# A change to a kernel

A Trainium2 kernel in Tile. Each change is traced through the code before it is run; then its result is given, and at the end why.

## The inputs

From the reference program:

~~~python
kernel_name = 'mk_seq_postln_d2_jaxref_r8_2a2c57'
~~~

The reference program's inputs, by name, type and shape:

~~~text
L0_attn_hidden_size: float32 [4, 256, 512]
L0_attn_Wq_c: float32 [192, 512]
L0_attn_bq_c: float32 [192]
L0_attn_Wq_up: float32 [6144, 192]
L0_attn_bq_up: float32 [6144]
L0_attn_Wkv_c: float32 [128, 512]
L0_attn_bkv_c: float32 [128]
L0_attn_Wkv_up: float32 [8192, 64]
L0_attn_bkv_up: float32 [8192]
L0_attn_Wo: float32 [512, 128]
L0_attn_bo: float32 [512]
L0_ffn_gate_wq: int32 [1376, 512]
L0_ffn_up_wq: int32 [1376, 512]
L0_ffn_down_wq: int32 [512, 1376]
L0_ffn_gate_scale: float32 [1376]
L0_ffn_up_scale: float32 [1376]
L0_ffn_down_scale: float32 [512]
L1_attn_wq: float32 [512, 6144]
L1_attn_wkv: float32 [512, 8256]
L1_attn_wo: float32 [4096, 512]
L1_ffn_W: float32 [512, 512]
L1_ffn_b: float32 [512]
L1_ffn_Wq: float32 [256, 512]
L1_ffn_Wk: float32 [256, 512]
L1_ffn_A: float32 [8, 16, 512]
L1_ffn_Bm: float32 [8, 512, 16]
~~~

## The kernel

This version passes the check below. Parts that the changes do not touch are left out, as marked.

~~~python
import math
from contextlib import ExitStack, contextmanager
import concourse.bass as bass
import concourse.tile as tile
from concourse import mybir
from concourse._compat import with_exitstack
from concourse.masks import make_identity
F32 = mybir.dt.float32
I32 = mybir.dt.int32
AF = mybir.ActivationFunctionType
ALU = mybir.AluOpType
AX = mybir.AxisListType
PSUM = bass.MemoryType.PSUM
P = 128
B, S, D = 4, 256, 512
N = B * S
NT = N // P
DC = D // P
NH = 32
GH = 4
NG = NH // GH
DN, DR, DV = 128, 64, 128
RQ, RKV = 192, 64
I = 1376
NI = -(-I // P)
NI2 = NI // 2
IL = I - 2 * NI2 * P
IW = [2 * P] * NI2 + [IL]
E, DK, R = 8, 32, 16
EPS = 1e-5
NEG = -1e30
QSCALE = 1.0 / math.sqrt(DN + DR)
@with_exitstack
def tile_decoder2(ctx: ExitStack, tc: tile.TileContext, a: dict, out: bass.AP):
    nc = tc.nc
    const = ctx.enter_context(tc.tile_pool(name="const", bufs=1))
    small = ctx.enter_context(tc.tile_pool(name="small", bufs=4))
    ps = {}
    @contextmanager
    def banks(name, **bufs):
        with tc.tile_pool(name=name, bufs=1, space=PSUM) as pool:
            ps["pool"], ps["bufs"] = pool, bufs
            yield
    def bank(tag, shape=(P, 512)):
        return ps["pool"].tile(list(shape), F32, tag=tag, name=f"ps_{tag}", bufs=ps["bufs"][tag])
    def wload(tag, shape, src):
        t = wts.tile(shape, F32, tag=tag, name=f"w_{tag}")
        nc.sync.dma_start(out=t, in_=src)
        return t
    def mm(o, pairs):
        for i, (l, r) in enumerate(pairs):
            nc.tensor.matmul(o, l, r, start=(i == 0), stop=(i == len(pairs) - 1))
    ident = const.tile([P, P], F32, name="ident")
    make_identity(nc, ident)
    mask = const.tile([P, 2, P], F32, name="mask")
# ... lines 56 to 60 left out
    dram = ctx.enter_context(tc.tile_pool(name="dram", bufs=1, space=bass.MemoryType.DRAM))
    xd = dram.tile([P, NT, D], F32, name="xd")
    attd = [dram.tile([P, GH, N], F32, name=f"attd{g}") for g in range(NG)]
    NV = NG // 2
    qd = [[dram.tile([P, 7, n, DN], F32, name=f"qd{n}_{g}") for n in (4, 3)] for g in range(NG)]
    vw = [[dram.tile([P, 7, 2, n, DV], F32, name=f"vw{n}_{g}") for n in (4, 3)] for g in range(NV)]
    vd = [dram.tile([P, NT, GH * DV], F32, name=f"vd{g}") for g in range(NG)]
    x = const.tile([P, NT, D], F32, name="x")
    xT = const.tile([P, DC, N], F32, name="xT")
    gsc = const.tile([P, NI], F32, name="gsc")
    usc = const.tile([P, NI], F32, name="usc")
    def layernorm(t, scalar=False):
        xt = x[:, t, :]
        if scalar:
            sq = small.tile([P, D], F32, name="sq", bufs=1)
            s1 = small.tile([P, 1], F32, name="s1")
            nc.scalar.activation(sq, xt, AF.Copy, accum_out=s1)
            nmean = small.tile([P, 1], F32, name="nmean")
            nc.vector.tensor_scalar(nmean, s1, -1.0 / D, None, ALU.mult)
            s2 = small.tile([P, 1], F32, name="s2")
            nc.scalar.activation(sq, xt, AF.Square, bias=nmean, accum_out=s2)
            ve = small.tile([P, 1], F32, name="ve")
            nc.vector.tensor_scalar(ve, s2, 1.0 / D, EPS, ALU.mult, ALU.add)
            sd = small.tile([P, 1], F32, name="sd")
            nc.scalar.activation(sd, ve, AF.Sqrt)
            rs = small.tile([P, 1], F32, name="rs")
            nc.vector.reciprocal(rs, sd)
            nmr = small.tile([P, 1], F32, name="nmr")
# ... lines 89 to 91 left out
        st = small.tile([P, 6], F32, name="st")
        nc.vector.bn_stats(st, xt)
        mv = small.tile([P, 2], F32, name="mv")
        nc.vector.bn_aggr(mv, st)
        ve = small.tile([P, 1], F32, name="ve")
        nc.vector.tensor_scalar(ve, mv[:, 1:2], EPS, None, ALU.add)
        sd = small.tile([P, 1], F32, name="sd")
        nc.scalar.activation(sd, ve, AF.Sqrt)
        rs = small.tile([P, 1], F32, name="rs")
        nc.vector.reciprocal(rs, sd)
        nc.vector.tensor_scalar(xt, xt, mv[:, 0:1], rs, ALU.subtract, ALU.mult)
    def turned(t, copy=nc.vector.tensor_copy):
        tp = bank("t", (P, DC, P))
        for d in range(DC):
            nc.tensor.transpose(tp[:, d, :], x[:, t, d * P:(d + 1) * P], ident)
        copy(xT[:, :, t * P:(t + 1) * P], tp)
    cmb = ctx.enter_context(tc.tile_pool(name="cmb", bufs=2))
    def combinations(eng, c, l11, l12, l21, l22):
        s2, s3, s4 = c
        eng.tensor_tensor(s3, l11, l21, ALU.subtract)
        eng.tensor_tensor(l21, l21, l22, ALU.add)
        eng.tensor_tensor(s2, l21, l11, ALU.subtract)
        eng.tensor_tensor(s4, l12, s2, ALU.subtract)
        return (l11, s2, l12, s3, l21, l22, s4)
    def thirds(c):
        return [c[:, i] for i in range(3)]
    def left(w, c):
        n = GH * DN // 2
        return combinations(nc.gpsimd, c, w[:, 0:2, :n], w[:, 2:4, :n], w[:, 0:2, n:], w[:, 2:4, n:])
    def inner_left(b, c):
        return combinations(nc.gpsimd, c, b[:, 0, :DN], b[:, 1, :DN], b[:, 0, DN:], b[:, 1, DN:])
    OUTER = ((2, 0), (1, 4), (3, 6), (5,))
    NP = NH // 2
    FP = 2
    ps0 = ExitStack()
    ps0.enter_context(banks("ps0", p=2, s=3, t=2, o=1))
    with tc.tile_pool(name="l0", bufs=1) as l0, tc.tile_pool(name="l0b", bufs=2) as l0b:
        wkn = l0.tile([P, NH, RKV + 1], F32, name="wkn")
        wma = l0.tile([P, P + 1, NH], F32, name="wma")
        wmb = l0.tile([P, P + 1, NP], F32, name="wmb")
        wmc = l0.tile([P, NP, 2], F32, name="wmc")
        qb = l0.tile([P, NH], F32, name="qb")
        bqn = l0.tile([P, NH], F32, name="bqn")
        wqc = l0.tile([P, DC, 2 * P], F32, name="wqc")
        wkvc = l0.tile([P, DC, DR + RKV], F32, name="wkvc")
        cb = l0.tile([P, 3], F32, name="cb")
        wvl = l0.tile([P, NP, DV], F32, name="wvl")
        bv = l0.tile([P, NH], F32, name="bv")
        wo0 = l0.tile([P, D], F32, name="wo0")
        bo = l0.tile([P, D], F32, name="bo")
        qcT = l0.tile([P, 2, N], F32, name="qcT")
        kT = l0.tile([P, N], F32, name="kT")
        cN = l0.tile([P, NT, RKV], F32, name="cN")
        def load_qn(g):
            t = l0b.tile([P, GH, RQ], F32, tag="wqn", name="wqn", bufs=NG)
            nc.sync.dma_start(out=t, in_=a["wqn"][:, g * GH:(g + 1) * GH, :])
            return t
        for c in range(DC):
            nc.scalar.dma_start(out=wqc[:, c, :], in_=a["wqc"][:, c, :])
            nc.scalar.dma_start(out=wkvc[:, c, :], in_=a["wkvc"][:, c, :])
# ... lines 152 to 171 left out
        same = l0b.tile([P, P], F32, tag="pT0", name="same")
        nc.gpsimd.memset(same, QSCALE)
        outs = [(bank("pst"[m]), hf, m) for hf in range(2) for m in range(3)]
        for c in range(DC):
            for pj, hf, m in outs:
                lhs = wkvc[:, c, :] if m == 2 else wqc[:, c, m * P:(m + 1) * P]
                nc.tensor.matmul(pj, lhs, xT[:, c, bass.ts(hf, 512)], start=(c == 0), stop=(c == DC - 1))
        for pj, hf, m in outs:
            cols = bass.ts(hf, 512)
# ... lines 181 to 198 left out
        bc = l0.tile([P, NH], F32, name="bc")
        def bias(h0, h1):
            n = h1 - h0
            wb = l0b.tile([P, n, RKV + 1], F32, tag="pT1", name="wb")
# ... lines 203 to 207 left out
            own = l0b.tile([P, n, RKV], F32, tag="pr", name="own", bufs=3)
# ... lines 209 to 223 left out
        def q_units(j):
# ... lines 225 to 228 left out
            def upper(hf):
                for n, h in enumerate(heads):
                    if hf == 0:
                        qh[h] = l0b.tile([P, N], F32, tag=f"qh{n}", name=f"qh{h}")
                    acc[n] = bank("p")
                    nc.tensor.matmul(
                        acc[n], wma[:, 1:, h], qcT[:, 0, bass.ts(hf, 512)], start=True, stop=False,
                    )
            def lower(hf):
                cols = bass.ts(hf, 512)
                for n, h in enumerate(heads):
                    half = slice(n * RKV, (n + 1) * RKV)
                    nc.tensor.matmul(
                        acc[n], wmb[half, 1:, j], qcT[half, 1, cols], start=False, stop=True,
                    )
                for n, h in enumerate(heads):
                    nc.scalar.activation(
                        qh[h][:, cols], acc[n], AF.Identity, bias=qb[:, h:h + 1], scale=QSCALE
                    )
# ... lines 248 to 250 left out
        beta = l0.tile([P, NT, NH], F32, name="beta")
        bT = l0b.tile([P, N], F32, tag="pc", name="bT", bufs=2 * FP)
# ... lines 253 to 266 left out
        oacc = l0.tile([P, N], F32, name="oacc")
        def scores0(j, b):
# ... lines 269 to 275 left out
            nmx = small.tile([P, 2, 2], F32, name="nmx")
# ... lines 277 to 279 left out
            nmb = small.tile([P, 2, 2], F32, name="nmb")
            nc.vector.tensor_tensor(nmb, nmx, be, ALU.subtract)
            bias = small.tile([P, 2, 2], F32, name="ebias")
            nc.vector.tensor_tensor(bias, nmb, be, ALU.add)
            pr = l0b.tile([P, 2, 2, S], F32, tag="pr", name="pr", bufs=3)
            sm = small.tile([P, 2, 2], F32, name="sm")
# ... lines 286 to 292 left out
        def softmax0(pr, sm):
            rc = small.tile([P, 2, 2], F32, name="rc")
            for i in range(2):
                nc.vector.reciprocal(rc[:, i, :], sm[:, i, :])
                for qt in range(2):
                    prs = pr[:, i, qt, :]
                    if i and qt:
                        nc.scalar.activation(prs, prs, AF.Copy, scale=rc[:, i, qt:qt + 1])
                    else:
                        nc.vector.tensor_scalar(prs, prs, rc[:, i, qt:qt + 1], None, ALU.mult)
            return pr
        def transposes0(pr):
            pTs = []
            for i in range(2):
# ... lines 307 to 312 left out
                pT = l0b.tile([P, 2, S], F32, tag=f"pT{i}", name=f"pT{i}")
# ... lines 314 to 317 left out
        def output0(j, b, pTs):
            if j not in pc:
                pc[j] = l0b.tile([P, N], F32, tag="pc", name=f"pc{j}", bufs=2 * FP)
            po = bank("o", (P, S))
            for kt in range(2):
                for i in range(2):
                    nc.tensor.matmul(
                        po[i * RKV:(i + 1) * RKV, :], cN[:, 2 * b + kt, :], pTs[i][:, kt, :],
                        start=(kt == 0), stop=(kt == 1),
                    )
            nc.scalar.copy(pc[j][:, bass.ts(b, S)], po)
        def value_unit(j0, hf):
            cols = bass.ts(hf, 512)
            pj = bank("s")
            mm(pj, [(wvl[:, j, :], pc[j][:, cols]) for j in range(j0, j0 + FP)])
            if j0 == 0:
                nc.vector.tensor_scalar(oacc[:, cols], pj, bvs, None, ALU.add)
            else:
                nc.vector.tensor_tensor(oacc[:, cols], pj, oacc[:, cols], ALU.add)
        def first_weights(name):
            t = cmb.tile([P, DC, IL + 2 * P], F32, tag="c", name=f"f0{name}")
            for c, out in ((NI2, t[:, :, :IL]), (0, t[:, :, IL:])):
                w, c0 = IW[c], c * DC * 2 * P
                for d in range(0, DC, 2):
                    wi = l0b.tile([P, 2, w], I32, tag="wqn", name="wi0", bufs=NG)
# ... lines 343 to 346 left out
            cf = cmb.tile([P, 3, 2, P], F32, tag="cc", name=f"c0{name}")
# ... lines 348 to 350 left out
        def prepare(src, db, dc):
            w = l0b.tile([P, DC, GH * DN], F32, tag="ws", name="ws")
            nc.sync.dma_start(out=w, in_=src)
            outer = left(w, [
                l0b.tile([P, 2, 2 * DN], F32, tag="wqn", name="ws1", bufs=NG) for _ in range(3)
            ])
            for p, pair in enumerate(OUTER):
                c = l0b.tile([P, 2, 3, DN], F32, tag="wqn", name="ws2", bufs=NG)
                for e, i in enumerate(pair):
# ... lines 360 to 362 left out
                    )
                nc.sync.dma_start(out=dc[:, 2 * p:2 * p + len(pair)], in_=c[:, :len(pair)])
        jobs = [(a["wv1"][2 * g + s], *(t[:, :, s] for t in vw[g])) for g in (3, 2, 1, 0) for s in range(2)]
        jobs += [(a["wq1"][g], *qd[g]) for g in range(NG)]
        pending, flush = [], []
        for j in range(NP):
# ... lines 369 to 375 left out
            for b in range(B):
                pr, sm = scores0(j, b)
                now = pending.pop(0) if len(pending) == 2 else None
                if now:
                    pTs = transposes0(now[2])
# ... lines 381 to 404 left out
    wts = ctx.enter_context(tc.tile_pool(name="wts", bufs=2))
    class Stored:
        def __init__(self, tiles, paired):
            self.tiles, self.paired, self.inner = tiles, paired, {}
        def get(self, p):
            pair = OUTER[p] if self.paired else OUTER[p // 2][p % 2:p % 2 + 1]
            bc = []
            for tag, n, src in (("qb", 4, self.tiles[0]), ("qc", 3, self.tiles[1])):
                t = wts.tile([P, 2, n, DN], F32, tag=tag, name=tag, bufs=3)
                if self.paired:
                    nc.sync.dma_start(out=t[:, :len(pair)], in_=src[:, 2 * p:2 * p + len(pair)])
                else:
                    nc.sync.dma_start(out=t, in_=src[:, p])
                bc.append(t)
            for e, i in enumerate(pair):
                b, c = ([t[:, e, k] if self.paired else t[:, :, k] for k in range(n)] for t, n in zip(bc, (4, 3)))
                self.inner[i] = (b[0], c[0], b[2], c[1], b[1], b[3], c[2])
    Q = 2 * P
    HN = N // 2
    x2 = {i: wts.tile([P, 4, Q], F32, tag=f"x2{i}", name=f"x2{i}", bufs=1) for i in (2, 0)}
    right, inner = {}, {}
    def xblock(k, m):
        return xT[:, 2 * k:2 * k + 2, m * HN:(m + 1) * HN]
    right[0], right[2], right[4], right[6] = xblock(0, 0), xblock(1, 0), xblock(0, 1), xblock(1, 1)
    def blocks2(i, eng=nc.vector):
        def xb(k, m):
            return right[i][:, k, m * Q:(m + 1) * Q]
        t1, t2, t3, t4 = (x2[i][:, n] for n in range(4))
        eng.tensor_tensor(t1, xb(0, 1), xb(0, 0), ALU.subtract)
        eng.tensor_tensor(t2, xb(1, 1), t1, ALU.subtract)
        eng.tensor_tensor(t3, xb(1, 1), xb(0, 1), ALU.subtract)
        eng.tensor_tensor(t4, xb(1, 0), t2, ALU.subtract)
        inner[i] = (xb(0, 0), t2, xb(1, 0), t3, t1, t4, xb(1, 1))
    with tc.tile_pool(name="f0", bufs=1) as f0:
        dsc = f0.tile([P, D], F32, name="dsc")
        nc.sync.dma_start(out=dsc, in_=a["rows"][:, 1, :])
        hT = f0.tile([P, NI, N], F32, name="hT")
        wd = f0.tile([P, NI, D], F32, name="wd")
        t2d = f0.tile([P, NI2, Q], F32, name="t2d")
        t3d = f0.tile([P, NI2, Q], F32, name="t3d")
        t4d = f0.tile([P, NI2, Q], F32, name="t4d")
        hd = f0.tile([P, 4, P], F32, name="hd")
        def load_wd(c):
            w = min(P, I - c * P)
            wi = wts.tile([P, D], I32, tag="qb", name="wid", bufs=3)
            nc.sync.dma_start(out=wi[:w], in_=a["wd"][c * P:c * P + w, :])
            nc.gpsimd.tensor_copy(wd[:w, c, :], wi[:w])
            nc.gpsimd.tensor_tensor(wd[:w, c, :], wd[:w, c, :], dsc[:w], ALU.mult)
        def minus(eng, out, l, r):
            eng.tensor_tensor(out, l, r, ALU.subtract)
        with tc.tile_pool(name="f0w", bufs=3) as f0w:
            def load_gu(name, c):
                w, c0 = IW[c], c * DC * 2 * P
                wi = wts.tile([P, DC, w], I32, tag="qb", name=f"wi{name}", bufs=3)
                nc.sync.dma_start(
                    out=wi, in_=a[name][:, c0:c0 + DC * w].rearrange("p (d i) -> p d i", d=DC)
                )
                wf = f0w.tile([P, DC, w], F32, tag="w", name=f"f{name}")
                for d in range(0, DC, 2):
                    nc.gpsimd.tensor_copy(wf[:, d:d + 2], wi[:, d:d + 2])
                l11, l12 = wf[:, 0:2, 0:P], wf[:, 2:4, 0:P]
                l21, l22 = wf[:, 0:2, P:], wf[:, 2:4, P:]
                cf = f0w.tile([P, 4, 2, P], F32, tag="c", name=f"c{name}")
# ... lines 468 to 473 left out
            def last_chunk(hf):
                cols = bass.ts(hf, 512)
                pg = bank("p")
                mm(pg[:IL], [(wl[0][:, d, :], xT[:, d, cols]) for d in range(DC)])
                pu = bank("s")
                mm(pu[:IL], [(wl[1][:, d, :], xT[:, d, cols]) for d in range(DC)])
                h = hT[:IL, NI - 1, cols]
                nc.scalar.activation(h, pg[:IL], AF.Silu, scale=gsc[:IL, NI - 1:NI])
                nc.vector.scalar_tensor_tensor(h, pu[:IL], usc[:IL, NI - 1:NI], h, ALU.mult, ALU.mult)
            def input_blocks(hf):
                def xb(k, m):
                    c0 = (2 * hf + m) * Q
                    return xT[:, 2 * k:2 * k + 2, c0:c0 + Q]
                t = f0.tile([P, 3, 2, Q], F32, name=f"xc{hf}")
                t2, t3, t4 = (t[:, i] for i in range(3))
                t1 = xb(0, 1)
                minus(nc.vector, t3, xb(1, 1), t1)
                minus(nc.vector, t1, t1, xb(0, 0))
                minus(nc.vector, t2, xb(1, 1), t1)
                minus(nc.vector, t4, xb(1, 0), t2)
                return (xb(0, 0), t2, xb(1, 0), t3, t1, t4, xb(1, 1))
            def products(lhs, rhs, dst):
                banks_of = {}
                def product(i, tag, first):
                    if first:
                        banks_of[tag] = bank(tag, (P, Q))
                    for k in range(2):
                        nc.tensor.matmul(
                            banks_of[tag], lhs[i][:, k, :], rhs[i][:, k, :],
                            start=first and k == 0, stop=k == 1, skip_group_check=True,
                        )
                    return banks_of[tag]
                def plus(o, acc, other):
                    nc.vector.tensor_tensor(o, acc, other, ALU.add)
                p1 = f0w.tile([P, Q], F32, tag="p1", name="p1", bufs=2)
# ... lines 509 to 520 left out
            for c in range(NI2):
# ... lines 522 to 526 left out
                for hf in range(2):
                    quarters = [slice((2 * hf + m) * Q, (2 * hf + m + 1) * Q) for m in range(2)]
                    cols = bass.ts(hf, 512)
                    up = f0w.tile([P, 2, 512], F32, tag="up", name="up", bufs=1)
# ... lines 531 to 540 left out
            def wblock(k, n):
                return wd[:, k * NI2:(k + 1) * NI2, n * Q:(n + 1) * Q]
# ... lines 543 to 548 left out
        pv = [Stored(vw[g], False) for g in range(NV)]
        vorder = [(3, 0), (3, 1), (2, 0), (2, 1)]
        vorder += [(g, p) for g in (3, 2, 1, 0) for p in range(7) if (g, p) not in vorder]
        with tc.tile_pool(name="f0d", bufs=2) as f0d:
            def sums(tt):
                def hb(k, m):
                    return hT[:, k * NI2:(k + 1) * NI2, (2 * tt + m) * P:(2 * tt + m + 1) * P]
                c = f0d.tile([P, 4, NI2, P], F32, name="sh")
# ... lines 557 to 566 left out
            def down(tt, lhs, last):
                banks_of = {}
                def product(i, tag, first, extra=None):
                    if first:
                        banks_of[tag] = bank(tag, (P, Q))
                    acc = banks_of[tag]
                    for k in range(NI2):
                        nc.tensor.matmul(
                            acc, lhs[i][:, k, :], rightd[i][:, k, :],
                            start=first and k == 0, stop=extra is None and k == NI2 - 1,
                            skip_group_check=True,
                        )
# ... lines 579 to 587 left out
                p1 = f0d.tile([P, Q], F32, name="p1d")
                def plus(o, acc):
                    nc.vector.tensor_tensor(o, acc, o, ALU.add)
# ... lines 591 to 603 left out
            for tt in range(NT // 2):
# ... lines 605 to 608 left out
                if tt == NT // 2 - 2:
                    for g, p in vorder[:3]:
                        pv[g].get(p)
                for m in range(2):
# ... lines 613 to 618 left out
                    blocks2(2)
                    blocks2(0)
    ps0.close()
    NSLOT = 3 * GH
    with banks("ps1", b0=1, b1=1, b2=1, s=2, t=2, o=1), \
            tc.tile_pool(name="l1", bufs=2) as l1, tc.tile_pool(name="l1x", bufs=1) as l1x:
        qn, kn, v = {}, {}, {}
        x2o = l1x.tile([P, 5 * GH, Q], F32, tag="x2o", name="x2")
        x2.update({i: x2o[:, 4 * n:4 * n + 4] for n, i in enumerate((1, 4, 3, 6, 5))})
        def xcomb(i, l, r):
            if i not in right:
                right[i] = l1x.tile([P, 2, HN], F32, tag=f"t{i}", name=f"t{i}")
            nc.vector.tensor_tensor(right[i], l, r, ALU.subtract)
        def input_blocks2():
            for t in (NT - 2, NT - 1):
                turned(t, nc.scalar.copy)
            xcomb(3, xblock(1, 1), xblock(0, 1))
            xcomb(4, xblock(0, 1), xblock(0, 0))
            xcomb(1, xblock(1, 1), right[4])
            blocks2(1)
            blocks2(4)
            xcomb(5, xblock(1, 0), right[1])
            for i in (3, 6, 5):
                blocks2(i, nc.gpsimd)
        def seven(multiply, shape, dst, scale=1.0, tags=("b0", "b1", "b2"), hold="p1", bufs=2):
            st, o = {}, {}
            b0, b1, b2 = tags
            def product(i, tag, first):
                if first:
                    st[tag] = bank(tag, (P, *shape))
                multiply(i, st[tag], first)
                return st[tag]
            def copy(key, acc):
                nc.scalar.activation(o[key], acc, AF.Copy, scale=scale)
            def plus(key, acc, other):
                nc.vector.scalar_tensor_tensor(o[key], acc, scale, o[other], ALU.mult, ALU.add)
            def first():
                o[None] = l1.tile([P, *shape], F32, tag=hold, name="p1", bufs=bufs)
                o.update({(n, m): dst(n, m) for n in range(2) for m in range(2)})
                copy(None, product(0, b0, True))
            return [
                first,
                lambda: plus((0, 1), product(1, b1, True), None),
                lambda: plus((1, 1), product(4, b2, True), None),
                lambda: copy((0, 0), product(2, b0, False)),
                lambda: plus((1, 1), product(3, b1, False), (1, 1)),
                lambda: plus((0, 1), product(6, b2, False), (0, 1)),
                lambda: plus((1, 0), product(5, b1, False), None),
            ]
        free, where = list(range(NSLOT)), {}
        def slot(key, shape=(P, N)):
            where[key] = free.pop(0)
            return l1.tile(list(shape), F32, tag=f"s{where[key]}", name=f"slot_{key}", bufs=1)
        class Weights:
            def __init__(self, src):
                self.src, self.inner = src, {}
            def load(self, slots=False):
                if slots:
                    self.w = [l1.tile([P, 2, D], F32, tag=f"s{n}", name="ws", bufs=1) for n in slots]
                    for k in range(2):
                        nc.sync.dma_start(out=self.w[k], in_=self.src[:, 2 * k:2 * k + 2])
                else:
                    w = l1.tile([P, DC, GH * DN], F32, tag="w", name="w", bufs=1)
                    nc.sync.dma_start(out=w, in_=self.src)
                    self.w = [w[:, 2 * k:2 * k + 2] for k in range(2)]
                    self.whole = w
            def combine(self):
                self.left = left(self.whole, thirds(cmb.tile([P, 3, 2, 2 * DN], F32, tag="c", name="c")))
            def get(self, p):
                c = cmb.tile([P, 2, 3, DN], F32, tag="cc", name="cc")
                for e, i in enumerate(OUTER[p]):
                    self.inner[i] = inner_left(self.left[i], thirds(c[:, e]))
        turn = [0]
        def tags_next():
            turn[0] += 1
            return ("b0", "b1", "b2") if turn[0] % 2 else ("b0", "b2", "b1")
        def woven(units):
            flat = [u for us in units for u in us]
            for n in range(1, len(units)):
                k = sum(len(us) for us in units[:n])
                flat[k - 1], flat[k] = flat[k], flat[k - 1]
            return flat
        def stages_qk(pr, g, store, scale):
            parts = {}
            def units_of(p):
                pair = OUTER[p]
                def multiply(k, acc, first):
                    for e, i in enumerate(pair):
                        nc.tensor.matmul(
                            acc[:, e, :], pr.inner[i][k], inner[i][k],
                            start=first and e == 0, stop=True, skip_group_check=True,
                        )
                def dst(n, m):
                    if p == 0:
                        return store[GH * g + n].rearrange("p (t m c) -> p m t c", t=2, m=2)[:, m]
                    return parts[p][:, 2 * n + m].rearrange("p (e c) -> p e c", e=2)[:, :len(pair)]
                def add(out, l, r):
                    for n in range(2):
                        def c(row, col):
                            h = store[GH * g + 2 * row + n][:, col * HN:(col + 1) * HN]
                            return h.rearrange("p (m c) -> p m c", m=2)
                        rr = c(*r) if isinstance(r, tuple) else parts[p].rearrange(
                            "p s (e c) -> p s e c", e=2)[:, 2 * n:2 * n + 2, pair.index(r)]
                        eng = nc.vector if g == 0 and n == 0 else nc.gpsimd
                        eng.tensor_tensor(c(*out), c(*l), rr, ALU.add)
                def begin():
                    if p == 0:
                        for n in range(GH):
                            store[GH * g + n] = slot((store is qn, GH * g + n))
                    else:
                        parts[p] = x[:, 4 * (p % 2):4 * (p % 2) + 4, :]
                def end():
                    if p == 0:
                        add((0, 0), (0, 0), (0, 1))
                    elif p == 1:
                        add((0, 1), (0, 1), 1)
                        add((1, 1), (0, 1), 4)
                    elif p == 2:
                        add((1, 0), (0, 1), 3)
                        add((0, 1), (1, 1), 6)
                        add((1, 1), (1, 1), 3)
                    else:
                        add((1, 0), (1, 0), 5)
                us = seven(multiply, (len(pair), Q), dst, scale, tags_next())
                us[0] = lambda u=us[0]: (begin(), u())
                us[-1] = lambda u=us[-1]: (u(), end())
                return [(u, len(pair)) for u in us]
            return [dict(units=units_of(p), ahead=lambda p=p: pr.get(p)) for p in range(len(OUTER))]
        def stages_v(g):
            pr, heads, st = pv[g], (2 * g, 2 * g + 1), {}
            def block(i=None):
                if i is None:
                    i = turnx[0] = (turnx[0] + 1) % 4
                    if i < 2:
                        return [x[:, 4 * i + 2 * k:4 * i + 2 * k + 2, :] for k in range(2)]
                    i += 2
                return [
                    l1.tile([P, 2, GH * DV], F32, tag=f"s{2 * i + k}", name="vb", bufs=1) for k in range(2)
                ]
            def result(n, m):
                if (n, m) not in st:
                    if g % 2:
                        st[n, m] = block(2 * n + m)
                    else:
                        h = heads[n]
                        if h not in v:
                            v[h] = l1.tile([P, NT, GH * DV], F32, tag="v", name=f"v{h}")
                        for mm in range(2):
                            st[n, mm] = [v[h][:, 4 * mm + 2 * k:4 * mm + 2 * k + 2, :] for k in range(2)]
                return st[n, m]
            def add(out, l, r):
                for k in range(2):
                    for t in range(2):
                        eng = nc.vector if k and t else nc.gpsimd
                        eng.tensor_tensor(out[k][:, t], l[k][:, t], r[k][:, t], ALU.add)
            def store(n, m):
                if g:
                    for k in range(2):
                        t0 = 4 * m + 2 * k
                        nc.sync.dma_start(out=vd[heads[n]][:, t0:t0 + 2, :], in_=st[n, m][k])
            def stage(p, tags):
                i = OUTER[p // 2][p % 2]
                def multiply(k, acc, first):
                    for t in range(2):
                        nc.tensor.matmul(
                            acc[:, t, :].rearrange("p (h c) -> p h c", h=2),
                            inner[i][k][:, t * P:(t + 1) * P], pr.inner[i][k],
                            start=first and t == 0, stop=True, skip_group_check=True,
                        )
                def dst(n, m):
                    if n == m == 0:
                        st[i] = result(0, 0) if i == 2 else result(0, 1) if i == 0 else block()
                    return st[i][m][:, :, n * 2 * DV:(n + 1) * 2 * DV]
                def end():
                    u = st.get(0)
                    if i == 0:
                        add(st[2], st[2], u)
                        store(0, 0)
                    elif i == 1:
                        add(u, u, st[1])
                    elif i == 4:
                        add(result(1, 1), u, st[4])
                    elif i == 3:
                        add(result(1, 0), u, st[3])
                    elif i == 6:
                        add(u, st[1, 1], st[6])
                        store(0, 1)
                        add(st[1, 1], st[1, 1], st[3])
                        store(1, 1)
                    elif i == 5:
                        add(st[1, 0], st[1, 0], st[5])
                        store(1, 0)
                us = seven(multiply, (2, 2 * DV), dst, tags=tags)
                us[-1] = lambda u=us[-1]: (u(), end())
                return us
            return stage
        turnx = [1]
        ov, even = {}, []
        def o_load(r):
            if r == 0:
                ov[0] = l1.tile([P, GH, N], F32, tag="v", name="att0")
                xo = l1x.tile([P, 5 * GH, Q], F32, tag="x2o", name="xo")
                ov[1] = xo[:, :4 * GH].rearrange("p (h t) c -> p h (t c)", t=4)
                odd = [xo[:, 4 * GH:], *(wts.tile([P, 4, Q], F32, tag=f"x2{i}", name=f"xo{i}", bufs=1) for i in (2, 0))]
                ov["c"] = ([
                    l1x.tile([P, 2, HN], F32, tag=f"t{i}", name=f"to{i}") for i in (1, 3, 5)
                ], [t.rearrange("p (h t) c -> p h (t c)", t=2) for t in odd])
            nc.sync.dma_start(out=ov[r % 2], in_=attd[r])
        def stages_o(pr, r):
            n, box, stages = D // 2, {}, []
            def ahead():
                r11, r12, r21, r22 = (
                    pr.w[k][:, :, m * n:(m + 1) * n] for k in range(2) for m in range(2)
                )
                u = cmb.tile([P, 3, 2, n], F32, tag="c", name="cu")
                u2, u3, u4 = thirds(u)
                nc.gpsimd.tensor_tensor(u3, r22, r12, ALU.subtract)
                nc.gpsimd.tensor_tensor(r12, r12, r11, ALU.subtract)
                nc.gpsimd.tensor_tensor(u2, r22, r12, ALU.subtract)
                nc.gpsimd.tensor_tensor(u4, r21, u2, ALU.subtract)
                box["right"] = (r11, u2, r21, u3, r12, u4, r22)
                l11, l12, l21, l22 = (
                    ov[r % 2][:, 2 * k:2 * k + 2, m * HN:(m + 1) * HN] for m in range(2) for k in range(2)
                )
                s2, s3, s4 = ov["c"][r % 2]
                eng = nc.gpsimd if r else nc.vector
                eng.tensor_tensor(s3, l11, l21, ALU.subtract)
                eng.tensor_tensor(l21, l21, l22, ALU.add)
                eng.tensor_tensor(s2, l21, l11, ALU.subtract)
                eng.tensor_tensor(s4, l12, s2, ALU.subtract)
                box["left"] = (l11, s2, l12, s3, l21, l22, s4)
            for t0 in (0, 2):
                st = {}
                xb = [[x[:, 4 * m + t0:4 * m + t0 + 2, k * n:(k + 1) * n] for k in range(2)] for m in range(2)]
                def product(i, tag, first, t0=t0, st=st):
                    if first:
                        st[tag] = bank(tag, (P, 2, n))
                    for tt in range(2):
                        for k in range(2):
                            nc.tensor.matmul(
                                st[tag][:, tt, :], box["left"][i][:, k, (t0 + tt) * P:(t0 + tt + 1) * P],
                                box["right"][i][:, k, :], start=first and tt == 0 and k == 0,
                                stop=k == 1, skip_group_check=True,
                            )
                    return st[tag]
                def plus(m, k, *args, xb=xb, product=product):
                    acc = product(*args)
                    nc.vector.tensor_tensor(xb[m][k], acc, xb[m][k], ALU.add)
                def first(st=st, product=product):
                    st["p1"] = l1.tile([P, 2, n], F32, tag="p1", name="po1")
                    nc.scalar.copy(st["p1"], product(0, "b0", True))
                def last(st=st, xb=xb, plus=plus):
                    plus(1, 0, 5, "b1", False)
                    for m, k in ((1, 1), (0, 1), (1, 0)):
                        nc.gpsimd.tensor_tensor(xb[m][k], xb[m][k], st["p1"], ALU.add)
                stages.append(dict(units=[(u, 4) for u in (
                    first,
                    lambda plus=plus: plus(0, 1, 1, "b1", True),
                    lambda plus=plus: plus(1, 1, 4, "b2", True),
                    lambda plus=plus: plus(0, 0, 2, "b0", False),
                    lambda plus=plus: plus(1, 1, 3, "b1", False),
                    lambda plus=plus: plus(0, 1, 6, "b2", False),
                    last,
                )]))
            stages[0]["ahead"] = ahead
            stages[0]["w"] = lambda: pr.load(False if r % 2 else even)
            return stages
        def scores1(h, b):
            sc = bank("s", (P, 3, P))
            q0, q1 = bass.ts(2 * b, P), bass.ts(2 * b + 1, P)
            mm(sc[:, 0, :], [(qn[h][:, q0], kn[h][:, q0])])
            mm(sc[:, 1:3, :], [(qn[h][:, q1], kn[h][:, b * S:(b + 1) * S])])
            diag = sc[:, 0:3:2, :]
            nc.vector.tensor_tensor(diag, diag, mask, ALU.add)
            nmx = small.tile([P, 2], F32, name="nmx")
            parts = (slice(0, 1), slice(1, 3))
            for qt, pt in enumerate(parts):
                nc.vector.tensor_reduce(nmx[:, qt:qt + 1], sc[:, pt, :], AX.XY, ALU.max, negate=True)
            pr = l1.tile([P, 3, P], F32, tag="pr", name="pr", bufs=3)
            sm = small.tile([P, 2], F32, name="sm")
            for qt, pt in enumerate(parts):
                nc.scalar.activation(
                    pr[:, pt, :], sc[:, pt, :], AF.Exp, bias=nmx[:, qt:qt + 1],
                    accum_out=sm[:, qt:qt + 1],
                )
            if b == B - 1:
                free.extend((where[(True, h)], where[(False, h)]))
            return pr, sm
        def softmax1(pr, sm):
            rc = small.tile([P, 2], F32, name="rc")
            nc.vector.reciprocal(rc, sm)
            for qt, pt in enumerate((slice(0, 1), slice(1, 3))):
                nc.scalar.activation(pr[:, pt, :], pr[:, pt, :], AF.Copy, scale=rc[:, qt:qt + 1])
            return pr
        def transposes1(pr):
            tp = bank("t", (P, 3, P))
            for i in range(3):
                nc.tensor.transpose(tp[:, i, :], pr[:, i, :], ident)
            pT = l1.tile([P, 3, P], F32, tag="pT", name="pT")
            nc.vector.tensor_copy(pT, tp)
            return pT
        def output1(h, b, pT):
            g, hh = divmod(h, GH)
            hv = slice(hh * DV, (hh + 1) * DV)
            po = bank("o", (P, S))
            nc.tensor.matmul(po, v[g][:, 2 * b, hv], pT[:, 0:2, :], start=True, stop=False)
            nc.tensor.matmul(po[:, P:], v[g][:, 2 * b + 1, hv], pT[:, 2, :], start=False, stop=True)
            att = l1.tile([P, S], F32, tag="att", name="att", bufs=3)
            nc.scalar.copy(att, po)
            nc.sync.dma_start(out=attd[g][:, hh, b * S:(b + 1) * S], in_=att)
        values = {g: stages_v(g) for g in range(NV)}
        groups = []
        for g in range(NG):
            wq, wk = Stored(qd[g], True), Weights(a["wk1"][g])
            sq, sk = stages_qk(wq, g, qn, QSCALE), stages_qk(wk, g, kn, 1.0)
            if g == NG - 1:
                groups.append([*sq[:3], *sk[:3]])
                rest = [sq[3], sk[3]]
            else:
                groups.append([*sq, *sk])
            if g:
                sq[0]["load"], sq[2]["load"] = wk.load, wk.combine
            else:
                first = [wk.load, wk.combine, *(st["ahead"] for st in (sk[0], *sq[:3]))]
                for st in (sk[0], *sq[:3]):
                    del st["ahead"]
            if g > 1:
                def values_of(g=g):
                    v[g] = l1.tile([P, NT, GH * DV], F32, tag="v", name=f"v{g}")
                    nc.sync.dma_start(out=v[g], in_=vd[g])
                sk[0]["load"] = values_of
        so = [stages_o(Weights(a["wo1"][r]), r) for r in range(NG)]
        flat = [st for grp in groups + [rest] + so for st in grp]
        for st, nxt in zip(flat, flat[1:]):
            if "ahead" in nxt and nxt is not so[0][0]:
                st["next"] = nxt["ahead"]
        flat[0]["next"] = flat[3]["ahead"]
        del flat[2]["next"]
        for r in range(1, NG - 1):
            so[r][0]["att"] = lambda r=r: o_load(r + 1)
            so[r][0]["load"] = so[r + 1][0]["w"]
        def back(t0):
            for t in (t0, t0 + 2):
                nc.sync.dma_start(out=x[:, t:t + 2, :], in_=xd[:, t:t + 2, :])
        so[0][0]["load"] = lambda: back(4)
        vunits = [values[g](p, ("s", "t", "o") if n % 2 else ("b0", "b1", "b2")) for n, (g, p) in enumerate(vorder)]
        for n, us in enumerate(vunits):
            def begin(n=n, u=us[0]):
                if n + 3 < len(vorder):
                    later = vorder[n + 3]
                    pv[later[0]].get(later[1])
                else:
                    first[n + 6 - len(vorder)]()
                if len(vorder) - 7 <= n < len(vorder) - 4:
                    first[n + 7 - len(vorder)]()
                u()
                if n == 1:
                    input_blocks2()
            us[0] = begin
        for u in woven(vunits):
            u()
        def units_of(stages):
            units = []
            for st in stages:
                def begin(st=st):
                    for key in ("load", "att", "next"):
                        if key in st:
                            st[key]()
                (u, w), rest = st["units"][0], st["units"][1:]
                units += [((lambda begin=begin, u=u: (begin(), u())), w), *rest]
            return units
        for u, _ in units_of(groups[0]):
            u()
        pending = None
        for g in range(NG):
            last = g == NG - 1
            units = units_of(rest + so[0] + so[1]) if last else units_of(groups[g + 1])
            total, at, todo = sum(w for _, w in units), 0, {}
            for u, w in units:
                todo.setdefault((2 * at + w) * 4 * GH * B // (4 * total), []).append(u)
                at += w
            for i in range(GH * B):
                h, b = GH * g + i // B, i % B
                pr, sm = scores1(h, b)
                for u in todo.get(2 * i, ()):
                    u()
                if pending:
                    pT = transposes1(pending[2])
                for u in todo.get(2 * i + 1, ()):
                    u()
                if pending:
                    output1(pending[0], pending[1], pT)
                pending = (h, b, softmax1(pr, sm))
                if last and i == 0:
                    o_load(0)
                    even.extend((free.pop(0), free.pop(0)))
                    for r in range(2):
                        so[r][0]["w"]()
                    so[0][0]["ahead"]()
                    o_load(1)
                    back(0)
        output1(pending[0], pending[1], transposes1(pending[2]))
        iscale = 1.0 / math.sqrt(DK)
        free[:] = [n for n in range(NSLOT) if n not in (*even, 5, 6, 7, 8)]
        def wslot(shape, src):
            t = slot(len(free), shape)
            nc.sync.dma_start(out=t, in_=src)
            return t
        wqk = [wslot([P, 2, 2 * E * DK], a["wqk"][:, 2 * k:2 * k + 2, :]) for k in range(2)]
        wA, wB = wslot([P, DC, E * R], a["wA"]), wslot([P, D], a["wB"])
        fb = wslot([P, D], a["rows"][:, 2, :])
        wf = l1.tile([P, DC, D], F32, tag="v", name="wf")
        nc.sync.dma_start(out=wf, in_=a["wf"])
        def routing(t):
            xts = [xT[:, d, bass.ts(t, P)] for d in range(DC)]
            pqk = bank("b1", (P, 2, E * DK))
            mm(pqk, [(xts[d], wqk[d // 2][:, d % 2, :]) for d in range(DC)])
            qs = l1.tile([P, E * DK], F32, tag="s5", name="qs", bufs=1)
            nc.scalar.copy(qs, pqk[:, 0, :])
            qk = l1.tile([P, E, DK], F32, tag="s6", name="qk", bufs=1)
            nc.vector.tensor_tensor(qk.rearrange("p e d -> p (e d)"), pqk[:, 1, :], qs, ALU.mult)
            se = small.tile([P, E], F32, name="se")
            nc.vector.tensor_reduce(se, qk, AX.X, ALU.add)
            nmx = small.tile([P, 1], F32, name="nmx1")
            nc.vector.tensor_reduce(nmx, se, AX.X, ALU.max, negate=True)
            nms = small.tile([P, 1], F32, name="nms")
            nc.vector.tensor_scalar(nms, nmx, iscale, None, ALU.mult)
            we = small.tile([P, E], F32, name="we")
            sm = small.tile([P, 1], F32, name="sm1")
            nc.scalar.activation(we, se, AF.Exp, bias=nms, scale=iscale, accum_out=sm)
            rc = small.tile([P, 1], F32, name="rc1")
            nc.vector.reciprocal(rc, sm)
            wn = small.tile([P, E], F32, name="wn")
            nc.vector.tensor_scalar(wn, we, rc, None, ALU.mult)
            return wn
        def expert_linear(t, wn):
            xts = [xT[:, d, bass.ts(t, P)] for d in range(DC)]
            ph = bank("b2", (P, E, R))
            mm(ph, [(xts[d], wA[:, d, :]) for d in range(DC)])
            hw = l1.tile([P, E, R], F32, tag="s7", name="hw", bufs=1)
            nc.vector.tensor_tensor(hw, ph, wn.unsqueeze(2).to_broadcast([P, E, R]), ALU.mult)
            tp = bank("t", (P, P))
            nc.tensor.transpose(tp, hw.rearrange("p e r -> p (e r)"), ident)
            hwT = l1.tile([P, P], F32, tag="s8", name="hwT", bufs=1)
            nc.scalar.copy(hwT, tp)
            po = bank("o")
            mm(po, [(xts[d], wf[:, d, :]) for d in range(DC)] + [(hwT, wB)])
            nc.gpsimd.tensor_tensor(x[:, t, :], x[:, t, :], fb, ALU.add)
            nc.vector.tensor_tensor(x[:, t, :], po, x[:, t, :], ALU.add)
            layernorm(t)
            nc.sync.dma_start(out=out[t * P:(t + 1) * P, :], in_=x[:, t, :])
        halves = ((0, 1, 4, 5), (2, 3, 6, 7))
        for r in range(2, NG):
            for n, st in enumerate(so[r]):
                for u, _ in units_of([st]):
                    u()
                if r == NG - 1:
                    for t in halves[n]:
                        layernorm(t)
        for t in halves[0]:
            turned(t, nc.scalar.copy)
        order = (*halves[0], *halves[1])
        wn = routing(order[0])
        for n, t in enumerate(order):
            now = wn
            if n in (1, 2):
                for t1 in halves[1][2 * n - 2:2 * n]:
                    turned(t1, nc.scalar.copy)
            if n + 1 < NT:
                wn = routing(order[n + 1])
            expert_linear(t, now)
def _layouts(i):
    import numpy as np
    def chunks(w):
        return w.reshape(-1, P, w.shape[1]).transpose(1, 0, 2)
    def groups(w):
        return w.reshape(DC, P, NG, GH * DN).transpose(2, 1, 0, 3)
    def int_chunks(w):
        wt = chunks(w.T)
        return np.concatenate([wt[:, :, 2 * c * P:2 * c * P + n].reshape(P, -1) for c, n in enumerate(IW)], axis=1)
    def columns(s):
        full = np.zeros((NI * P,), s.dtype)
        full[:I] = s
        return full.reshape(NI, P).T
    i = {k: np.asarray(v) for k, v in i.items()}
    x = i["L0_attn_hidden_size"].reshape(N, D)
    wqc = i["L0_attn_Wq_c"]
    bqc = i["L0_attn_bq_c"]
    q = np.concatenate([i["L0_attn_Wq_up"], i["L0_attn_bq_up"][:, None]], axis=1)
    q = q.reshape(NH, DN + DR, RQ + 1)
    qr = q[:, DN:].transpose(2, 1, 0)
    kv = np.concatenate([i["L0_attn_Wkv_up"], i["L0_attn_bkv_up"][:, None]], axis=1)
    kv = kv.reshape(NH, DN + DV, RKV + 1)
    wkv = i["L1_attn_wkv"]
    o = {
# ... lines 1114 to 1124 left out
        "wkn": np.concatenate([kv[:, :DN, RKV:], kv[:, :DN, :RKV]], axis=2).transpose(1, 0, 2),
        "wvl": kv[:, DN:, :RKV].reshape(NH // 2, 2, DV, RKV).transpose(1, 3, 0, 2).reshape(P, NH // 2, DV),
        "bv": kv[:, DN:, RKV].T,
        "wo0": i["L0_attn_Wo"].T,
# ... lines 1129 to 1138 left out
        "wv1": groups(
            wkv[:, NH * DN:NH * (DN + DV)].reshape(D, NG // 2, GH, 2, DV).transpose(0, 1, 3, 2, 4).reshape(D, NH * DV)
        ),
        "wo1": i["L1_attn_wo"].reshape(NG, GH, DV, D).transpose(0, 2, 1, 3),
        "wf": chunks(i["L1_ffn_W"].T),
        "wqk": chunks(np.concatenate([i["L1_ffn_Wq"], i["L1_ffn_Wk"]], axis=0).T),
# ... lines 1145 to 1148 left out
def kernel(**inputs):
# ... lines 1150 to 1153 left out
    for name, v in _layouts(inputs).items():
        arrays[f"in_{name}"] = v
        args[name] = nc.dram_tensor(
            f"in_{name}", v.shape, mybir.dt.from_np(v.dtype), kind="ExternalInput"
        ).ap()
    out = nc.dram_tensor("out_0", (N, D), F32, kind="ExternalOutput").ap()
# ... lines 1160 to 1164 left out
~~~

## The check

Each version is built for the chip and then run in the instruction-level simulator with its race detector on. The run must end, and the outputs must be finite and agree with the reference within bounds. A version can fail by a data race, a semaphore race, a deadlock, NaN or inf, wrong values, a read of memory that it has not written, or a refusal by the build. The simulator fills memory that was never written with NaN and refuses most reads of bytes that still belong to an earlier tile. Tile gives a tile its slot at its first write; tiles of one tag take their slots in the order in which the code first writes them, while other ready work may be reordered; a deadlock over slots is found when the kernel is built.

## Change 1, to the kernel above

~~~diff
--- before.py
+++ after.py
@@ -751,7 +751,10 @@
                     i = turnx[0] = (turnx[0] + 1) % 4
                     if i < 2:
                         return [x[:, 4 * i + 2 * k:4 * i + 2 * k + 2, :] for k in range(2)]
-                    i += 2
+                    if i == 2:
+                        t = l1.tile([P, DC, GH * DV], F32, tag="w", name="vb", bufs=1)
+                        return [t[:, 2 * k:2 * k + 2] for k in range(2)]
+                    i += 1
                 return [
                     l1.tile([P, 2, GH * DV], F32, tag=f"s{2 * i + k}", name="vb", bufs=1) for k in range(2)
                 ]
~~~

### Trace

1. The diff has one hunk, in `block()` of `stages_v`. For `i == 2` it returns two halves of a new `l1` tile with tag "w", shape [P, DC, GH*DV], bufs=1. For `i == 3` it uses `i += 1`, giving tags s8, s9. Before, i=2 gave s8, s9 and i=3 gave s10, s11. No PSUM bank or explicit semaphore is touched.

2. Shape and space. The new tile holds 4×512×4 = 8192 bytes per partition. `Weights.load` has `l1.tile([P, DC, GH * DN], F32, tag="w", name="w", bufs=1)`, also 8192 bytes with the same bufs, so the tag does not grow. s10 and s11 remain in use through `slot()`. Each half is [P, 2, 512], as the old blocks were. The writers are ScalarE `activation`, VectorE `scalar_tensor_tensor` and GpSimd `tensor_tensor`, all legal into SBUF.

3. Rotation. `turnx = [1]`. `OUTER[p // 2][p % 2]` for p = 0..6 gives i = 2, 0, 1, 4, 3, 6, 5. `block()` without an argument is called only for i in 1, 4, 3, 6, 5, five times per g. `vorder` begins (3,0), (3,1), (2,0), (2,1), then (3,2..6), (2,2..6), (1,0..6), (0,0..6): 28 units, indices 0 to 27.
 - g=3: i=1→turn 2 (w), 4→3, 3→0, 6→1, 5→2 (w).
 - g=2: 1→3, 4→0, 3→1, 6→2 (w), 5→3.
 - g=1: 1→0, 4→1, 3→2 (w), 6→3, 5→0.
 - g=0: 1→1, 4→2 (w), 3→3, 6→0, 5→1.
 In g=0, i=4 is p=3, and (0,0) is n=21, so this "w" block belongs to n=24.

4. Does s8/s9 collide with the result blocks? `result` calls `block(2 * n + m)` with 0..3, which skips the `if i is None` branch and takes s0..s7. No overlap. Successive s8/s9 blocks are four calls apart. The longest-lived block is `st[3]`, read at i=3 and in `add(st[1, 1], st[1, 1], st[3])` at i=6, one call later. Each is finished before the next one is written.

5. Do the "w" blocks collide among themselves? n=4 is read in its own `end()`, as are n=8 and n=12. The block at n=18 (g=1, i=3) is last read at the end of n=19. Each successor is written later in the code than its predecessor's last read, so these form a plain chain.

6. The other user of "w". `first = [wk.load, wk.combine, sk[0].ahead, sq[0..2].ahead]` for g=0. `len(vorder) - 7 <= n < len(vorder) - 4` is 21 ≤ n < 24, calling `first[n + 7 - 28]`:
 - n=21: `wk.load`, which DMAs into a "w" tile.
 - n=22: `wk.combine`.
 - n=23: `sk[0]["ahead"]`, that is `wk.get(0)`.
 For n = 25, 26, 27 the `else` calls `first[3..5]`, the `Stored.get` loads into `wts`. The weight tile is written at n=21, after the n=18 block's last read at n=19, so it gets the slot.

7. How long does the weight tile live? `left(self.whole, ...)` returns `(l11, s2, l12, s3, l21, l22, s4)`. Indices 0, 2, 4, 5 are views of `w` itself. `get(p)` does `inner_left(self.left[i], ...)`, whose result again keeps views `l11, l12, l21, l22` of `b`. For p=0 the pair is (2, 0), so `pr.inner[2]` and `pr.inner[0]` point into `w`. They are read by `nc.tensor.matmul(acc[:, e, :], pr.inner[i][k], inner[i][k], ...)` in the sk stages, which run in `for u, _ in units_of(groups[0])`, after all vunits. The tile stays live until sk[3] (i=5).

8. The order of first writes on "w" is therefore weights (n=21), then vb (n=24). The first write to vb is `plus((0, 1), ...)` at n=24, since `dst(0, 1)` is `st[i][1]`. It needs the single slot, which is released only after sk[3]'s matmuls of group 0.

9. Can those matmuls run first by reordering? Unit n=24 is even, so its tags are b0, b1, b2, each with one buffer. `product(1, b1, True)` fills a b1 tile, whose readers are `plus((0, 1), ...)` and later `plus` calls, all writing vb. The sk stages use `tags_next()`, always b0, b1, b2. Their b1 tiles are written later in the code, so they queue behind n=24's tile. The cycle is:
 - vb's write waits for the "w" slot;
 - the slot waits for the sk matmuls;
 - the sk matmuls wait for bank b1;
 - b1 waits for n=24's `plus`, which is vb's write.
 A second path runs through `p1` (tag "p1", bufs=2), which those `plus` calls also read. No schedule breaks this.

10. Remaining places. The later `wk.load` and `pr.load(False)` come after every vunit and add no new overlap. `woven` swaps only the last step of one unit with the first of the next, and leaves n=21 before n=24. All deciding lines are printed.

11. Weighing. Space, shapes and engine legality hold, and no read of stale bytes arises. The slot cycle of step 9 is certain on every schedule. The forecast is a deadlock, found when the kernel is built.

Verdict before the run: it deadlocks (chance of passing: 3 in 100).

### Result

The version deadlocked.

~~~text
DeadlockException: Deadlock detected!
Tile cc_7119 (needed by I-7120, InstTensorTensor from kernel.py::111) is waiting for a slot of tag 'cc' (without tag= or offset=, a tile's tag is its name) of pool 'cmb' (bufs=2); all of that tag's slots are held by cc_6779, cc_7079.
Tile vb_6822 (needed by I-6837, InstTensorScalarPtr from kernel.py::654) is waiting for a slot of tag 'w' of pool 'l1' (bufs=1); all of that tag's slots are held by w_6707.
Tile ps_b0_6892 (needed by I-6893, InstMatmult from kernel.py::786) is waiting for a slot of tag 'b0' of pool 'ps1' (bufs=1); all of that tag's slots are held by ps_b0_6823.
Tile ps_b1_6903 (needed by I-6904, InstMatmult from kernel.py::786) is waiting for a slot of tag 'b1' of pool 'ps1' (bufs=1); all of that tag's slots are held by ps_b1_6834.
Tile ps_b2_6907 (needed by I-6908, InstMatmult from kernel.py::786) is waiting for a slot of tag 'b2' of pool 'ps1' (bufs=1); all of that tag's slots are held by ps_b2_6838.
Tile qb_6851 (needed by I-6852, InstDMACopy from kernel.py::415) is waiting for a slot of tag 'qb' (without tag= or offset=, a tile's tag is its name) of pool 'wts' (bufs=3); all of that tag's slots are held by qb_6703, qb_6775, qb_6817.
Tile qc_6853 (needed by I-6854, InstDMACopy from kernel.py::415) is waiting for a slot of tag 'qc' (without tag= or offset=, a tile's tag is its name) of pool 'wts' (bufs=3); all of that tag's slots are held by qc_6705, qc_6777, qc_6819.
If the tiles on a line above must be live at the same time, raise bufs= for their tag or give some of them another tag.
  line 1163, in kernel: with tile.TileContext(nc) as tc:
~~~

## Trying a fix

Steps 8 and 9 found this. The vb_6822 line puts I-6837 behind w_6707 on l1 tag 'w' (bufs=1). Held banks ps_b0_6823, ps_b1_6834 and ps_b2_6838 block ps_b0_6892, ps_b1_6903 and ps_b2_6907. Group 0 needs a block outside 'w'; skipping its turn also keeps s10 and s11 unused by vb.

~~~diff
--- before.py
+++ after.py
@@ -750,4 +750,6 @@
                 if i is None:
                     i = turnx[0] = (turnx[0] + 1) % 4
+                    if i == 2 and g == 0:
+                        i = turnx[0] = 3
                     if i < 2:
                         return [x[:, 4 * i + 2 * k:4 * i + 2 * k + 2, :] for k in range(2)]
~~~

Group 0 now takes turns 1, 3, 0, 1, 3, so the last vb on 'w' is n=18's, read by n=19 and followed only by weights. The risk is earlier reuse: s8/s9 return at n=27 after n=24's last read, and x[:, 4:8] returns at n=26 after n=23's. st[3] keeps x[:, 0:4] until n=26 ends, and the woven start of n=27 uses s8/s9. No space is added, so a pass is likely. Chance of passing: 92 in 100.

The patched version passed the check.

The pass bears out the cause and the lifetimes counted for turns 1, 3, 0, 1, 3; the patched version was not run on a chip. The patch cures the fault: no group-0 block needs "w". It gives up "w" for group 0 and one block of its rotation, so s8/s9 and `x[:, 4:8, :]` are reused sooner. Giving group 0's turn 2 the tags s10, s11 would be another place, untested.

## Why change 1 failed

The deciding rule is the message's own: tiles of one tag that, in the order written, must be live at the same time need more `bufs` or another tag. Here the weights stay live through the views that `left` and `inner_left` return. Before the change turn 2 used s8, s9, which no weight tile shared while the `vunits` ran.

On a chip. The build stops while the instructions are being ordered, so no program exists and nothing reaches a chip.

The trace in hindsight. Steps 8 and 9 decided it, and they hold. The rotation of step 3 and the indices of step 6 recount correctly.

One claim in step 2 is false: GpSimd never writes the new vb tile. Only `copy` on ScalarE and `plus` on VectorE write it, and `add` only reads it.

Step 9 also says that the `plus` calls on b1 read `p1`. The middle one, `plus((1, 1), product(3, b1, False), (1, 1))`, does not; the other two do.

One claim in step 9 is given without its argument: "A second path runs through `p1`". That tag has two slots and n=24 holds one, so the path needs a second holder. `sq[2]` would be one: it writes `x[:, 0:4, :]`, which n=26's `add(u, st[1, 1], st[6])` must read first, and that add needs n=24's result. The banks block earlier, and the message lists no `p1` waiter. The trace followed b1; the message shows b0 and b2 held as well.

The three blocks left to group 0 are enough, because `st[3]`, the longest-lived, is last read one unit after its own.

To carry over. When a tile is moved onto a `bufs=1` tag that another tile already uses, run the rotation and the prefetch conditions to get the order of first writes on that tag. Follow views returned by helpers to the holder's last read, and check whether that read waits, directly or through other tiles' slots, for a write of the new tile.
